# Two-layer compressed interaction network with ReLU and per-sample sums

A Trainium2 kernel in raw Bass, and a series of changes to it. Each change is traced through the code, then its result is given.

The kernel walks 128 chunks of 512 columns (eight samples of 64 dims), four per loop body, with layer 0 running three chunks ahead of layer 1. Vector forms field products into the four-slot ring `z`, scalar copies the rounded high parts into `zh`, gpsimd and vector subtract to obtain the low parts `zl`, and tensor accumulates weight-times-product matmuls into `out0` and `out1`. Sync loads `au` and `qv`, and copies layer 0's rectified rows from `h` into `p_sb`, from which layer 1's products are formed. Scalar applies the ReLUs and the layer 0 sums, and vector reduces `r1` into `sum1`. Each engine runs its own stream; counting semaphores such as `z_ready`, `zh_ready`, `group_done`, `layer0_done` and `h_ready` order every hand-over and every reuse of a slot or bank.

## The reference

~~~python
import numpy as np
import jax
import jax.numpy as jnp
def _softmax(x, axis=-1):
    return jax.nn.softmax(x, axis=axis)
def _gelu(x):
    return jax.nn.gelu(x, approximate=True)
def _silu(x):
    return jax.nn.silu(x)
def _sigmoid(x):
    return jax.nn.sigmoid(x)
def _layernorm(x, axis=-1, eps=1e-05):
    m = jnp.mean(x, axis=axis, keepdims=True)
    v = jnp.var(x, axis=axis, keepdims=True)
    return (x - m) / jnp.sqrt(v + eps)
def _scatter_add(tgt, idx, src, axis=0):
    return tgt.at[idx].add(src)
def _segment_sum(src, seg, n):
    return jax.ops.segment_sum(src, seg, n)
kernel_name = 'mk_rec_standalone_d1_rec_r8_06926e'
def setup_inputs(seed: int=0):
    np.random.seed(seed)
    _w = jnp.asarray
    def _rec_inputs():
        import jax
        import jax.numpy as jnp
        _rk = jax.random.key(seed)
        r_inputs = -0.000292821 + 1.00034 * jax.random.normal(jax.random.fold_in(_rk, 1), (1024, 32, 64), jnp.float32)
        return r_inputs
    r_inputs = _rec_inputs()
    def _L0_rec_setup():
        import jax, jax.numpy as jnp
        import numpy as np
        B, F_SIZE, DIM = (256, 32, 64)
        LAYER_SIZES = (128, 128)
        def _cin_forward(inputs, Ws, bs):
            batch, _, dim = inputs.shape
            x0 = inputs
            h = inputs
            finals = []
            n_layers = len(Ws)
            for i in range(n_layers):
                H = h.shape[1]
                M = x0.shape[1]
                z = jnp.einsum('bhd,bmd->bhmd', h, x0).reshape(batch, H * M, dim)
                out = jnp.einsum('bcd,oc->bod', z, Ws[i]) + bs[i][None, :, None]
                out = jax.nn.relu(out)
                size = Ws[i].shape[0]
                if i != n_layers - 1:
                    h = out[:, :size // 2, :]
                    finals.append(out[:, size // 2:, :])
                else:
                    finals.append(out)
            result = jnp.concatenate(finals, axis=1)
            return jnp.sum(result, axis=-1)
        key = jax.random.key(seed)
        k1, k2, k3 = jax.random.split(key, 3)
        inputs = jax.random.normal(k1, (B, F_SIZE, DIM), dtype=jnp.float32)
        W0 = jax.random.normal(k2, (128, F_SIZE * F_SIZE), dtype=jnp.float32) * 0.03
        b0 = jnp.zeros((128,), dtype=jnp.float32)
        W1 = jax.random.normal(k3, (128, 64 * F_SIZE), dtype=jnp.float32) * 0.03
        b1 = jnp.zeros((128,), dtype=jnp.float32)
        return {'inputs': inputs, 'W0': W0, 'b0': b0, 'W1': W1, 'b1': b1}
    _L0_rec_all = _L0_rec_setup()
    _L0_rec_in = {k: v for k, v in _L0_rec_all.items() if k in ('W0', 'b0', 'W1', 'b1')}
    del _L0_rec_all
    return {'r_inputs': r_inputs, 'L0_rec_W0': _L0_rec_in['W0'], 'L0_rec_b0': _L0_rec_in['b0'], 'L0_rec_W1': _L0_rec_in['W1'], 'L0_rec_b1': _L0_rec_in['b1']}
def reference(r_inputs, L0_rec_W0, L0_rec_b0, L0_rec_W1, L0_rec_b1):
    import jax
    import jax.numpy as jnp
    def _L0_rec_ref(inputs, W0, b0, W1, b1):
        import jax, jax.numpy as jnp
        import numpy as np
        B, F_SIZE, DIM = (256, 32, 64)
        LAYER_SIZES = (128, 128)
        def _cin_forward(inputs, Ws, bs):
            batch, _, dim = inputs.shape
            x0 = inputs
            h = inputs
            finals = []
            n_layers = len(Ws)
            for i in range(n_layers):
                H = h.shape[1]
                M = x0.shape[1]
                z = jnp.einsum('bhd,bmd->bhmd', h, x0).reshape(batch, H * M, dim)
                out = jnp.einsum('bcd,oc->bod', z, Ws[i]) + bs[i][None, :, None]
                out = jax.nn.relu(out)
                size = Ws[i].shape[0]
                if i != n_layers - 1:
                    h = out[:, :size // 2, :]
                    finals.append(out[:, size // 2:, :])
                else:
                    finals.append(out)
            result = jnp.concatenate(finals, axis=1)
            return jnp.sum(result, axis=-1)
        return _cin_forward(inputs, (W0, W1), (b0, b1))
    y = _L0_rec_ref(r_inputs, L0_rec_W0, L0_rec_b0, L0_rec_W1, L0_rec_b1)
    return y
_drawn_inputs = setup_inputs
def setup_inputs(seed=0):
    import zlib
    import numpy as np
    out = dict(_drawn_inputs(seed))
    spreads = {'L0_rec_b0': (0.0, 0.1), 'L0_rec_b1': (0.0, 0.1)}
    factors = {}
    for name, (base, spread) in spreads.items():
        noise = np.random.default_rng([zlib.crc32(name.encode()), seed]).standard_normal(out[name].shape)
        drawn = base * np.exp(spread * noise) if base else spread * noise
        out[name] = jnp.asarray(drawn.astype(out[name].dtype))
    for name, factor in factors.items():
        out[name] = (out[name] * factor).astype(out[name].dtype)
    return out
~~~

## The kernel

This version passes the check below.

~~~python
from contextlib import ExitStack
import concourse.bass as bass
from concourse import mybir
F32 = mybir.dt.float32
F32R = mybir.dt.float32r
ALU = mybir.AluOpType
ACT = mybir.ActivationFunctionType
AX_X = mybir.AxisListType.X
P = 128
N = 512
H = 64
DIM = 64
BPC = N // DIM
BODY = 4
LEAD = 3
RING = 4
GPC = 5
SPLIT1 = 3
SPLIT0 = 1
assert LEAD < BODY and (BODY * GPC) % RING == 0
PAIRS = 40
COPY1, COPY2, COPY3 = [(0, 0, 40)], [(40, 0, 24), (104, 24, 16)], [(64, 0, 40)]
def past(count, n):
    return not isinstance(count, int) or count >= n
def build(nc, fields, spread, w0, w0swap, w1, takes, b0, b1, outT):
    S = fields.shape[1]
    CHUNKS = S // N
    BATCH = S // DIM
    assert CHUNKS % BODY == 0
    with ExitStack() as ctx:
        def sb(name, shape, dt=F32):
            return ctx.enter_context(nc.sbuf_tensor(name, shape, dt))
        def ps(name, shape):
            return ctx.enter_context(nc.psum_tensor(name, shape, F32))
        def sem(name):
            return ctx.enter_context(nc.semaphore(name))
        qv = sb("qv", [P, BODY, 5, N])
        au = sb("au", [P, 2, 2, N])
        z = sb("z", [P, RING, 4, N])
        zh = sb("zh", [P, RING, SPLIT1, N], F32R)
        zl = sb("zl", [P, RING, SPLIT1, N], F32R)
        pair_h = sb("pair_h", [P, 2, N], F32R)
        pair_l = sb("pair_l", [P, N], F32R)
        h = sb("h", [H, N])
        p_sb = sb("p_sb", [P, 2, 4, N])
        r1 = sb("r1", [P, N])
        staged_w1 = p_sb[:, 0].rearrange("p i n -> p (i n)").rearrange("p (s o) -> p s o", o=P)
        staged = z[:, RING - 1].rearrange("p s n -> p (s n)").rearrange("p (s o) -> p s o", o=P)
        staged_w0, staged_w0swap = staged[:, 0:5], staged[:, 5:10]
        w0f = sb("w0f", [P, 5, P])
        w0h = sb("w0h", [P, 5, P], F32R)
        w0l = sb("w0l", [P, 5, P], F32R)
        wuv_low = sb("wuv_low", [P, P])
        wuv = sb("wuv", [P, P], F32R)
        w1f = sb("w1f", [P, 4, P])
        w1h = sb("w1h", [P, 16, P], F32R)
        w1l = sb("w1l", [P, 16, P], F32R)
        takes_sb = sb("takes_sb", [P, 2])
        b0_sb = sb("b0_sb", [P, 1])
        b1_sb = sb("b1_sb", [P, 1])
        sum0 = sb("sum0", [P, BATCH + BODY * BPC])
        sum1 = sb("sum1", [P, BATCH])
        p_ps = ps("p_ps", [P, 4, N])
        au_ps = ps("au_ps", [P, 2, N])
        out0 = ps("out0", [P, N])
        out1 = ps("out1", [P, N])
        w0_loaded = sem("w0_loaded")
        w1_loaded = sem("w1_loaded")
        qv_loaded = [sem(f"qv_loaded{s}") for s in range(BODY)]
        au_loaded = [sem(f"au_loaded{s}") for s in range(BODY)]
        w0f_ready = sem("w0f_ready")
        w0h_ready = sem("w0h_ready")
        w0l_ready = sem("w0l_ready")
        w1h_ready = sem("w1h_ready")
        w1l_ready = sem("w1l_ready")
        au_ready = sem("au_ready")
        z_ready = sem("z_ready")
        zh_ready = sem("zh_ready")
        zl1_ready = sem("zl1_ready")
        zl0_ready = sem("zl0_ready")
        pair_ready = sem("pair_ready")
        pair_h_ready = sem("pair_h_ready")
        pair_l_ready = sem("pair_l_ready")
        group_done = sem("group_done")
        layer0_done = sem("layer0_done")
        h_ready = sem("h_ready")
        p_spread = sem("p_spread")
        p_ready = sem("p_ready")
        r1_ready = sem("r1_ready")
        sum0_ready = sem("sum0_ready")
        sum1_ready = sem("sum1_ready")
        stored = sem("stored")
        block = ctx.enter_context(nc.Block())
        def is_last(c, n=1):
            return isinstance(c, int) and c >= CHUNKS - n
        def leads(c):
            return LEAD + (min(c, CHUNKS - LEAD) if isinstance(c, int) else c)
        def group1(c, j):
            return 4 * c + leads(c) + j
        def slot1(c, k, j):
            return (group1(c, j) if isinstance(c, int) else k * GPC + LEAD + j) % RING
        def group0(c):
            return c if isinstance(c, int) and c < LEAD else c * GPC + 4 - 4 * LEAD
        def slot0(c, k):
            return (group0(c) if isinstance(c, int) else k * GPC + 4 - 4 * LEAD) % RING
        def run(eng, chunk):
            for k in range(BODY):
                chunk(k, k)
            with eng.Fori(BODY, CHUNKS - BODY, BODY) as base:
                for k in range(BODY):
                    chunk(base + k, k)
            for k in range(BODY):
                chunk(CHUNKS - BODY + k, k)
        def next_(k, n=1):
            return (k + n) % BODY
        @block.sync
        def _(sp):
            def load_au(c, k):
                if past(c, 2):
                    sp.wait_ge(au_ready, c - 1)
                sp.dma_start(au[:, k % 2], spread[0:2, :, bass.ds(c * N, N)].rearrange("a p n -> p a n")).then_inc(au_loaded[k], 16)
            def load_qv(c, k):
                if past(c, BODY):
                    sp.wait_ge(z_ready, (c - BODY) * GPC + LEAD + 4)
                sp.dma_start(qv[:, k, 0:4], bass.AP(fields.tensor, c * N, [[0, 16], [4 * S, 8], [S, 4], [1, N]])).then_inc(qv_loaded[k], 16)
                sp.dma_start(qv[:, k, 4], spread[2, :, bass.ds(c * N, N)]).then_inc(qv_loaded[k], 16)
            def spread_h(c, k):
                sp.wait_ge(h_ready, c + 1)
                for i in range(4):
                    sp.dma_start(p_sb[:, k % 2, i], h[i:H:4].unsqueeze(1).to_broadcast([H // 4, 8, N])).then_inc(p_spread, 16)
            def chunk(c, k):
                if not is_last(c):
                    load_au(c + 1, next_(k))
                if not past(c, LEAD):
                    load_qv(c, k)
                if isinstance(c, int) and c == 2:
                    sp.wait_ge(w1l_ready, 1)
                if past(c, 2):
                    spread_h(c - 2, next_(k, -2))
                if past(c, LEAD):
                    load_qv(c, k)
            sp.dma_start(staged_w0, w0).then_inc(w0_loaded, 16)
            sp.dma_start(staged_w0swap, w0swap).then_inc(w0_loaded, 16)
            load_au(0, 0)
            run(sp, chunk)
            spread_h(CHUNKS - 2, BODY - 2)
            spread_h(CHUNKS - 1, BODY - 1)
            sp.wait_ge(sum0_ready, CHUNKS)
            sp.wait_ge(sum1_ready, CHUNKS)
            sp.dma_start(outT[0:64, :], sum0[H:P, 0:BATCH]).then_inc(stored, 16)
            sp.dma_start(outT[64:192, :], sum1[:, :]).then_inc(stored, 16)
            sp.wait_ge(stored, 32)
        @block.scalar
        def _(act):
            act.dma_start(takes_sb[:], takes).then_inc(w0_loaded, 16)
            act.dma_start(b0_sb[:], b0).then_inc(w0_loaded, 16)
            def fetch(c, k):
                act.wait_ge(au_loaded[k], 16 * (c // BODY + 1))
                if past(c, 1):
                    act.wait_ge(pair_l_ready, 2 * c)
                nc.scalar.activation(au_ps[:], au[:, k % 2], ACT.Copy).then_inc(au_ready, 1)
            def high(group, slot, split):
                act.wait_ge(z_ready, group + 1)
                nc.scalar.activation(zh[:, slot, 0:split], z[:, slot, 0:split], ACT.Copy).then_inc(zh_ready, 1)
            def high1(c, k, i):
                high(group1(c, i), slot1(c, k, i), SPLIT1)
            def high0(c, k):
                high(group0(c), slot0(c, k), SPLIT0)
            def high_pair(c):
                act.wait_ge(pair_ready, c + 1)
                if past(c, 1):
                    act.wait_ge(layer0_done, c)
                nc.scalar.activation(pair_h[:], au_ps[:], ACT.Copy).then_inc(pair_h_ready, 1)
            def relu_h(c):
                act.wait_ge(layer0_done, c + 1)
                nc.scalar.activation(h[:], out0[0:H], ACT.Relu, bias=b0_sb[0:H]).then_inc(h_ready, 1)
            def fetch_p(c, k, half):
                if half == 0:
                    act.wait_ge(p_spread, 4 * 16 * (c + 1))
                if past(c, 1):
                    act.wait_ge(z_ready, group1(c - 1, 2 * half + 1) + 1)
                some = slice(2 * half, 2 * half + 2)
                nc.scalar.activation(p_ps[:, some], p_sb[:, k % 2, some], ACT.Copy).then_inc(p_ready, 1)
            def sums0(c):
                for b in range(BPC):
                    row = out0[H:P, b * DIM:(b + 1) * DIM]
                    last = nc.scalar.activation(row, row, ACT.Relu, bias=b0_sb[H:P],
                                                accum_out=sum0[H:P, bass.ds(c * BPC + b, 1)])
                last.then_inc(sum0_ready, 1)
            def relu1(c):
                act.wait_ge(group_done, group1(c, 3) + 1)
                if past(c, 1):
                    act.wait_ge(sum1_ready, c)
                nc.scalar.activation(r1[:], out1[:], ACT.Relu, bias=b1_sb[:]).then_inc(r1_ready, 1)
            fetch(0, 0)
            act.wait_ge(w0f_ready, 1)
            nc.scalar.activation(w0h[:], w0f[:], ACT.Copy).then_inc(w0h_ready, 1)
            high0(0, 0)
            high_pair(0)
            act.wait_ge(w1_loaded, 3 * 16)
            nc.scalar.activation(w1h[:], staged_w1, ACT.Copy).then_inc(w1h_ready, 1)
            fetch(1, 1)
            high0(1, 1)
            relu_h(0)
            sums0(0)
            high_pair(1)
            fetch(2, 2)
            high0(2, 2)
            fetch_p(0, 0, 0)
            fetch_p(0, 0, 1)
            relu_h(1)
            sums0(1)
            high_pair(2)
            def chunk(c, k):
                high1(c, k, 0)
                if not is_last(c, LEAD):
                    fetch(c + LEAD, next_(k, LEAD))
                if past(c, 1):
                    relu1(c - 1)
                high1(c, k, 1)
                if not is_last(c):
                    fetch_p(c + 1, next_(k), 0)
                if not is_last(c, 2):
                    relu_h(c + 2)
                high1(c, k, 2)
                high1(c, k, 3)
                if not is_last(c, 2):
                    sums0(c + 2)
                if not is_last(c, LEAD):
                    high0(c + LEAD, next_(k, LEAD))
                    high_pair(c + LEAD)
                if not is_last(c):
                    fetch_p(c + 1, next_(k), 1)
            run(act, chunk)
            relu1(CHUNKS - 1)
        @block.gpsimd
        def _(pool):
            for dst, src in ((staged_w1, w1), (b1_sb[:], b1), (w1f[:], w1.rearrange("p (i j) o -> p i j o", i=4)[:, :, 3])):
                pool.dma_start(dst, src).then_inc(w1_loaded, 16)
            def chunk(c, k):
                for i in range(4):
                    slot = slot1(c, k, i)
                    pool.wait_ge(zh_ready, group1(c, i) + 1)
                    nc.gpsimd.tensor_tensor(zl[:, slot], z[:, slot, 0:SPLIT1], zh[:, slot].bitcast(F32), ALU.subtract).then_inc(zl1_ready, 1)
            run(pool, chunk)
        @block.vector
        def _(dve):
            def products0(c, k):
                slot = slot0(c, k)
                dve.wait_ge(qv_loaded[k], 2 * 16 * (c // BODY + 1))
                dve.wait_ge(au_ready, c + 1)
                if past(c, LEAD):
                    dve.wait_ge(group_done, group0(c) - RING + 1)
                nc.vector.tensor_tensor(z[:, slot, 0:3], au_ps[:, 0].unsqueeze(1).to_broadcast([P, 3, N]), qv[:, k, 0:3], ALU.mult).then_inc(z_ready, 1)
            def products_pair(c, k):
                dve.wait_ge(z_ready, group0(c) + 1)
                nc.vector.tensor_tensor(au_ps[:], au_ps[:], qv[:, k, 3:5], ALU.mult).then_inc(pair_ready, 1)
            def products1(c, k, i):
                slot = slot1(c, k, i)
                if i % 2 == 0:
                    dve.wait_ge(p_ready, 2 * c + i // 2 + 1)
                if past(group1(c, i), RING):
                    dve.wait_ge(group_done, group1(c, i) - RING + 1)
                nc.vector.tensor_tensor(z[:, slot], p_ps[:, i].unsqueeze(1).to_broadcast([P, 4, N]), qv[:, k, 0:4], ALU.mult).then_inc(z_ready, 1)
            def low0(c, k):
                slot = slot0(c, k)
                dve.wait_ge(zh_ready, group0(c) + 1)
                nc.vector.tensor_tensor(zl[:, slot, 0:SPLIT0], z[:, slot, 0:SPLIT0], zh[:, slot, 0:SPLIT0].bitcast(F32), ALU.subtract).then_inc(zl0_ready, 1)
            def low_pair(c):
                dve.wait_ge(pair_h_ready, c + 1)
                nc.vector.tensor_tensor(pair_h[64:64 + PAIRS, 1], au_ps[64:64 + PAIRS, 1], pair_h[64:64 + PAIRS, 1].bitcast(F32), ALU.subtract).then_inc(pair_l_ready, 1)
                nc.vector.tensor_tensor(pair_l[:], au_ps[:, 0], pair_h[:, 0].bitcast(F32), ALU.subtract).then_inc(pair_l_ready, 1)
            def sums1(c):
                dve.wait_ge(r1_ready, c + 1)
                nc.vector.tensor_reduce(sum1[:, bass.ds(c * BPC, BPC)], r1[:].rearrange("p (b d) -> p b d", d=DIM), AX_X, ALU.add).then_inc(sum1_ready, 1)
            dve.wait_ge(w0_loaded, 4 * 16)
            nc.vector.tensor_tensor(w0f[:], staged_w0, staged_w0swap, ALU.add).then_inc(w0f_ready, 1)
            products0(0, 0)
            products_pair(0, 0)
            dve.wait_ge(w0h_ready, 1)
            nc.vector.tensor_tensor(w0l[:], w0f[:], w0h[:].bitcast(F32), ALU.subtract).then_inc(w0l_ready, 1)
            dve.wait_ge(w0l_ready, 1)
            nc.vector.tensor_scalar(wuv_low[:], w0l[:, 4].bitcast(F32), takes_sb[:, 1:2], None, ALU.mult).then_inc(w0l_ready, 1)
            dve.wait_ge(w0l_ready, 2)
            nc.vector.scalar_tensor_tensor(wuv[:], w0h[:, 4].bitcast(F32), takes_sb[:, 0:1], wuv_low[:], ALU.mult, ALU.add).then_inc(w0l_ready, 1)
            low0(0, 0)
            low_pair(0)
            products0(1, 1)
            products_pair(1, 1)
            low0(1, 1)
            low_pair(1)
            products0(2, 2)
            products_pair(2, 2)
            dve.wait_ge(w1h_ready, 1)
            nc.vector.tensor_tensor(w1l[:], staged_w1, w1h[:].bitcast(F32), ALU.subtract).then_inc(w1l_ready, 1)
            def chunk(c, k):
                products1(c, k, 0)
                if not is_last(c, 2):
                    low0(c + 2, next_(k, 2))
                    low_pair(c + 2)
                products1(c, k, 1)
                products1(c, k, 2)
                products1(c, k, 3)
                if past(c, 1):
                    sums1(c - 1)
                if not is_last(c, LEAD):
                    products0(c + LEAD, next_(k, LEAD))
                    products_pair(c + LEAD, next_(k, LEAD))
            run(dve, chunk)
            sums1(CHUNKS - 1)
        @block.tensor
        def _(pe):
            def contract1(c, k, i):
                slot = slot1(c, k, i)
                if i == 0 and past(c, 1):
                    pe.wait_ge(r1_ready, c)
                pe.wait_ge(zh_ready, group1(c, i) + 1)
                for j in range(SPLIT1):
                    nc.tensor.matmul(out1[:], w1h[:, 4 * i + j], zh[:, slot, j], start=i == 0 and j == 0, stop=False)
                    nc.tensor.matmul(out1[:], w1l[:, 4 * i + j], zh[:, slot, j], start=False, stop=False)
                nc.tensor.matmul(out1[:], w1f[:, i], z[:, slot, 3], start=False, stop=False)
                pe.wait_ge(zl1_ready, 4 * c + i + 1)
                for j in range(SPLIT1):
                    last = nc.tensor.matmul(out1[:], w1h[:, 4 * i + j], zl[:, slot, j], start=False, stop=i == 3 and j == SPLIT1 - 1)
                last.then_inc(group_done, 1)
            def contract0(c, k):
                slot = slot0(c, k)
                if past(c, 1):
                    pe.wait_ge(h_ready, c)
                    pe.wait_ge(sum0_ready, c)
                pe.wait_ge(zh_ready, group0(c) + 1)
                for j in range(SPLIT0):
                    nc.tensor.matmul(out0[:], w0h[:, j], zh[:, slot, j], start=j == 0, stop=False)
                    nc.tensor.matmul(out0[:], w0l[:, j], zh[:, slot, j], start=False, stop=False)
                for j in range(SPLIT0, 3):
                    nc.tensor.matmul(out0[:], w0f[:, j], z[:, slot, j], start=False, stop=False)
                pe.wait_ge(pair_h_ready, c + 1)
                nc.tensor.matmul(out0[:], w0h[:, 3], pair_h[:, 0], start=False, stop=False)
                nc.tensor.matmul(out0[:], w0l[:, 3], pair_h[:, 0], start=False, stop=False)
                pe.wait_ge(zl0_ready, c + 1)
                for j in range(SPLIT0):
                    last = nc.tensor.matmul(out0[:], w0h[:, j], zl[:, slot, j], start=False, stop=False)
                last.then_inc(group_done, 1)
                pe.wait_ge(pair_l_ready, 2 * (c + 1))
                nc.tensor.matmul(out0[:], w0h[:, 3], pair_l[:], start=False, stop=False)
                nc.tensor.matmul(out0[:], wuv[:], pair_h[:, 1], start=False, stop=True).then_inc(layer0_done, 1)
            pe.wait_ge(w0h_ready, 1)
            pe.wait_ge(w0l_ready, 3)
            for c in range(LEAD):
                contract0(c, c)
            pe.wait_ge(w1_loaded, 3 * 16)
            pe.wait_ge(w1h_ready, 1)
            pe.wait_ge(w1l_ready, 1)
            def chunk(c, k):
                for i in range(4):
                    contract1(c, k, i)
                if not is_last(c, LEAD):
                    contract0(c + LEAD, next_(k, LEAD))
            run(pe, chunk)
def kernel(r_inputs, L0_rec_W0, L0_rec_b0, L0_rec_W1, L0_rec_b1):
    import numpy as np
    import concourse.bacc as bacc
    from concourse.bass_utils import run_bass_kernel_spmd
    x = np.asarray(r_inputs)
    B, M, D = x.shape
    fields = np.ascontiguousarray(np.transpose(x, (1, 0, 2))).reshape(M, B * D)
    pairs = np.array([(4 * k + i, 4 * k + j) for k in range(4) for i in range(4) for j in range(i, 4)])
    s, i, mb = (t.reshape(-1) for t in np.meshgrid(np.arange(4), np.arange(4), np.arange(8), indexing="ij"))
    block = np.where(s < 3, (mb + s + 1) % 8, 4 + mb % 4)
    fa = (4 * block + i)[:, None]
    fq = 4 * mb[:, None] + np.arange(4)[None, :]
    w0t = np.concatenate([np.asarray(L0_rec_W0).T, np.zeros((1, 128), np.float32)], axis=0)
    uv = np.zeros((P, 2), int)
    rows = np.full((P, 5), 1024)
    swapped = np.full((P, 5), 1024)
    rows[:, 0:4] = fa * 32 + fq
    swapped[:, 0:4] = np.where(block[:, None] != mb[:, None], fq * 32 + fa, 1024)
    takes = np.zeros((P, 2), np.float32)
    for part, copy in ((0, COPY1), (1, COPY2), (0, COPY3)):
        for first, pair, n in copy:
            u, v = pairs[pair:pair + n, 0], pairs[pair:pair + n, 1]
            uv[first:first + n] = pairs[pair:pair + n]
            rows[first:first + n, 4] = u * 32 + v
            swapped[first:first + n, 4] = np.where(u != v, v * 32 + u, 1024)
            takes[first:first + n, part] = 1
    w1 = np.asarray(L0_rec_W1).reshape(128, 16, 4, 8, 4).transpose(1, 3, 2, 4, 0).reshape(128, 16, 128)
    spread = fields[np.stack([fa[:, 0], uv[:, 0], uv[:, 1]])]
    arrays = {"fields": fields, "spread": spread, "w0": w0t[rows], "w0swap": w0t[swapped], "w1": w1, "takes": takes,
              "b0": np.asarray(L0_rec_b0).reshape(128, 1), "b1": np.asarray(L0_rec_b1).reshape(128, 1)}
    arrays = {name: np.ascontiguousarray(a) for name, a in arrays.items()}
    nc = bacc.Bacc("TRN2", target_bir_lowering=False, num_devices=1)
    args = [nc.dram_tensor(name, a.shape, mybir.dt.from_np(a.dtype), kind="ExternalInput").ap() for name, a in arrays.items()]
    outT = nc.dram_tensor("outT", (192, B), F32, kind="ExternalOutput").ap()
    build(nc, *args, outT)
    res = run_bass_kernel_spmd(nc, [arrays], core_ids=[0])
    return np.ascontiguousarray(res.results[0]["outT"].T)
~~~

## The check

Each version is built for the chip and then run in the instruction-level simulator with its race detector on. The run must end, and the outputs must be finite and agree with the reference within bounds. A version can fail by a data race (a PSUM bank conflict among them), a semaphore race, a deadlock, NaN or inf, wrong values, a read of memory that it has not written, or a refusal by the build. The simulator fills memory that was never written with NaN and refuses most reads of bytes that still belong to an earlier tile.

## Change 1, to the kernel above

~~~diff
--- before.py
+++ after.py
@@ -41,10 +41,10 @@
         zl = sb("zl", [P, RING, SPLIT1, N], F32R)
         pair_h = sb("pair_h", [P, 2, N], F32R)
         pair_l = sb("pair_l", [P, N], F32R)
-        h = sb("h", [H, N])
+        h = sb("h", [H, 2, N])
         p_sb = sb("p_sb", [P, 2, 4, N])
         r1 = sb("r1", [P, N])
-        staged_w1 = p_sb[:, 0].rearrange("p i n -> p (i n)").rearrange("p (s o) -> p s o", o=P)
+        staged_w1 = p_sb[:, 1].rearrange("p i n -> p (i n)").rearrange("p (s o) -> p s o", o=P)
         staged = z[:, RING - 1].rearrange("p s n -> p (s n)").rearrange("p (s o) -> p s o", o=P)
         staged_w0, staged_w0swap = staged[:, 0:5], staged[:, 5:10]
         w0f = sb("w0f", [P, 5, P])
@@ -84,7 +84,7 @@
         group_done = sem("group_done")
         layer0_done = sem("layer0_done")
         h_ready = sem("h_ready")
-        p_spread = sem("p_spread")
+        p_spread = [sem(f"p_spread{s}") for s in range(2)]
         p_ready = sem("p_ready")
         r1_ready = sem("r1_ready")
         sum0_ready = sem("sum0_ready")
@@ -127,13 +127,13 @@
             def spread_h(c, k):
                 sp.wait_ge(h_ready, c + 1)
                 for i in range(4):
-                    sp.dma_start(p_sb[:, k % 2, i], h[i:H:4].unsqueeze(1).to_broadcast([H // 4, 8, N])).then_inc(p_spread, 16)
-            def chunk(c, k):
+                    sp.dma_start(p_sb[:, k % 2, i], h[i:H:4, k % 2].unsqueeze(1).to_broadcast([H // 4, 8, N])).then_inc(p_spread[k % 2], 16)
+            def chunk(c, k):
+                if not past(c, LEAD):
+                    load_qv(c, k)
                 if not is_last(c):
                     load_au(c + 1, next_(k))
-                if not past(c, LEAD):
-                    load_qv(c, k)
-                if isinstance(c, int) and c == 2:
+                if isinstance(c, int) and c == 3:
                     sp.wait_ge(w1l_ready, 1)
                 if past(c, 2):
                     spread_h(c - 2, next_(k, -2))
@@ -171,12 +171,12 @@
                 if past(c, 1):
                     act.wait_ge(layer0_done, c)
                 nc.scalar.activation(pair_h[:], au_ps[:], ACT.Copy).then_inc(pair_h_ready, 1)
-            def relu_h(c):
+            def relu_h(c, k):
                 act.wait_ge(layer0_done, c + 1)
-                nc.scalar.activation(h[:], out0[0:H], ACT.Relu, bias=b0_sb[0:H]).then_inc(h_ready, 1)
+                nc.scalar.activation(h[:, k % 2], out0[0:H], ACT.Relu, bias=b0_sb[0:H]).then_inc(h_ready, 1)
             def fetch_p(c, k, half):
                 if half == 0:
-                    act.wait_ge(p_spread, 4 * 16 * (c + 1))
+                    act.wait_ge(p_spread[k % 2], 4 * 16 * (c // 2 + 1))
                 if past(c, 1):
                     act.wait_ge(z_ready, group1(c - 1, 2 * half + 1) + 1)
                 some = slice(2 * half, 2 * half + 2)
@@ -197,20 +197,20 @@
             nc.scalar.activation(w0h[:], w0f[:], ACT.Copy).then_inc(w0h_ready, 1)
             high0(0, 0)
             high_pair(0)
+            fetch(1, 1)
+            high0(1, 1)
+            relu_h(0, 0)
+            high_pair(1)
+            sums0(0)
+            fetch(2, 2)
+            high0(2, 2)
             act.wait_ge(w1_loaded, 3 * 16)
             nc.scalar.activation(w1h[:], staged_w1, ACT.Copy).then_inc(w1h_ready, 1)
-            fetch(1, 1)
-            high0(1, 1)
-            relu_h(0)
-            sums0(0)
-            high_pair(1)
-            fetch(2, 2)
-            high0(2, 2)
+            relu_h(1, 1)
+            sums0(1)
+            high_pair(2)
             fetch_p(0, 0, 0)
             fetch_p(0, 0, 1)
-            relu_h(1)
-            sums0(1)
-            high_pair(2)
             def chunk(c, k):
                 high1(c, k, 0)
                 if not is_last(c, LEAD):
@@ -220,12 +220,11 @@
                 high1(c, k, 1)
                 if not is_last(c):
                     fetch_p(c + 1, next_(k), 0)
-                if not is_last(c, 2):
-                    relu_h(c + 2)
                 high1(c, k, 2)
                 high1(c, k, 3)
                 if not is_last(c, 2):
                     sums0(c + 2)
+                    relu_h(c + 2, next_(k, 2))
                 if not is_last(c, LEAD):
                     high0(c + LEAD, next_(k, LEAD))
                     high_pair(c + LEAD)
@@ -235,6 +234,7 @@
             relu1(CHUNKS - 1)
         @block.gpsimd
         def _(pool):
+            pool.wait_ge(qv_loaded[0], 2 * 16)
             for dst, src in ((staged_w1, w1), (b1_sb[:], b1), (w1f[:], w1.rearrange("p (i j) o -> p i j o", i=4)[:, :, 3])):
                 pool.dma_start(dst, src).then_inc(w1_loaded, 16)
             def chunk(c, k):
@@ -275,14 +275,14 @@
                 nc.vector.tensor_reduce(sum1[:, bass.ds(c * BPC, BPC)], r1[:].rearrange("p (b d) -> p b d", d=DIM), AX_X, ALU.add).then_inc(sum1_ready, 1)
             dve.wait_ge(w0_loaded, 4 * 16)
             nc.vector.tensor_tensor(w0f[:], staged_w0, staged_w0swap, ALU.add).then_inc(w0f_ready, 1)
-            products0(0, 0)
-            products_pair(0, 0)
             dve.wait_ge(w0h_ready, 1)
             nc.vector.tensor_tensor(w0l[:], w0f[:], w0h[:].bitcast(F32), ALU.subtract).then_inc(w0l_ready, 1)
             dve.wait_ge(w0l_ready, 1)
             nc.vector.tensor_scalar(wuv_low[:], w0l[:, 4].bitcast(F32), takes_sb[:, 1:2], None, ALU.mult).then_inc(w0l_ready, 1)
             dve.wait_ge(w0l_ready, 2)
             nc.vector.scalar_tensor_tensor(wuv[:], w0h[:, 4].bitcast(F32), takes_sb[:, 0:1], wuv_low[:], ALU.mult, ALU.add).then_inc(w0l_ready, 1)
+            products0(0, 0)
+            products_pair(0, 0)
             low0(0, 0)
             low_pair(0)
             products0(1, 1)
@@ -293,9 +293,11 @@
             products_pair(2, 2)
             dve.wait_ge(w1h_ready, 1)
             nc.vector.tensor_tensor(w1l[:], staged_w1, w1h[:].bitcast(F32), ALU.subtract).then_inc(w1l_ready, 1)
+            low0(2, 2)
+            low_pair(2)
             def chunk(c, k):
                 products1(c, k, 0)
-                if not is_last(c, 2):
+                if past(c, 1) and not is_last(c, 2):
                     low0(c + 2, next_(k, 2))
                     low_pair(c + 2)
                 products1(c, k, 1)
~~~

The change double-buffers h, splits p_spread by parity, stages w1 in p_sb[:, 1], reorders the preamble, and issues relu_h(c + 2) after sums0(c + 2) at the end of the scalar chunk. Two things are to be checked: whether sums0(c + 2) touches out0[H:P] only after layer0_done counts that chunk, and whether staged_w1 is fully read before spread_h(1) writes p_sb[:, 1].

`sums0(c)` contains no wait; its eight activations read and rewrite `out0[H:P, ...]`. In the kernel above, `relu_h(c + 2)` stood earlier in the chunk, so its `act.wait_ge(layer0_done, c + 1)` covered `sums0(c + 2)` as well. Here that wait is issued after the sums.

In chunk 0, of the waits ahead of `sums0(2)`, two reach furthest on tensor: `high_pair(2)` saw `layer0_done` 2, and `high1(0, k, 3)` saw `z_ready` 7. The latter follows `products1(0, k, 3)`, which waited for `group_done` 3. `contract0(2)` raises `group_done` to 3 on its `zl` matmul, then issues two more into `out0`, with `pair_l` and with `wuv`; only the last raises `layer0_done` to 3. Scalar may therefore read partitions 64-127 while those matmuls write the same 2 KiB bank, which the Trainium skill's PSUM page calls a collision.

`staged_w1` is read for `w1h` and `w1l`, and sync waits for `w1l_ready` at `c == 3` before `spread_h(1)`. That place holds; the unordered `out0` read decides.

Verdict: it fails with a data race.

Result: the version failed with a data race.

~~~text
PsumBankConflict: PSUM bank conflict (core 0): Activation READ(out0) and the earlier PE WRITE(out0) both use PSUM bank 6, partitions 64-95, and nothing orders them: the earlier instruction is PE instruction #27 and engine Activation is only synchronized with PE instructions through #25. Two engines may not access one 2048-byte PSUM bank within the same 32-partition quadrant at the same time, reads included and whether or not their bytes overlap (here partitions 0-127 on PE and 64-127 on Activation): the bank is one single-ported RAM per partition and the hardware does not arbitrate. On trn2 the NEFF runs to completion and NRT reports TRAINIUM_NC_ERROR_TYPE_PSUM_COLLISION (NRT_EXEC_COMPLETED_WITH_ERR, code 1004), a colliding read can return corrupted data and a colliding Activation or DVE write is mostly dropped; measured for every pairing of a PE write, an Activation read or write and a DVE read or write in one block, clean across quadrants and across banks. Order the two with a semaphore wait, or put them on different banks. (neuron-cc's scheduler fences such pairs, in a pass concourse does not run; Tile serializes the accesses to each PSUM bank.)
[cut]
~~~

## Change 2, to the kernel above

This one passes the check and is taken as given; some later changes start from it.

~~~diff
--- before.py
+++ after.py
@@ -41,10 +41,10 @@
         zl = sb("zl", [P, RING, SPLIT1, N], F32R)
         pair_h = sb("pair_h", [P, 2, N], F32R)
         pair_l = sb("pair_l", [P, N], F32R)
-        h = sb("h", [H, N])
+        h = sb("h", [H, 2, N])
         p_sb = sb("p_sb", [P, 2, 4, N])
         r1 = sb("r1", [P, N])
-        staged_w1 = p_sb[:, 0].rearrange("p i n -> p (i n)").rearrange("p (s o) -> p s o", o=P)
+        staged_w1 = p_sb[:, 1].rearrange("p i n -> p (i n)").rearrange("p (s o) -> p s o", o=P)
         staged = z[:, RING - 1].rearrange("p s n -> p (s n)").rearrange("p (s o) -> p s o", o=P)
         staged_w0, staged_w0swap = staged[:, 0:5], staged[:, 5:10]
         w0f = sb("w0f", [P, 5, P])
@@ -84,7 +84,7 @@
         group_done = sem("group_done")
         layer0_done = sem("layer0_done")
         h_ready = sem("h_ready")
-        p_spread = sem("p_spread")
+        p_spread = [sem(f"p_spread{s}") for s in range(2)]
         p_ready = sem("p_ready")
         r1_ready = sem("r1_ready")
         sum0_ready = sem("sum0_ready")
@@ -127,13 +127,13 @@
             def spread_h(c, k):
                 sp.wait_ge(h_ready, c + 1)
                 for i in range(4):
-                    sp.dma_start(p_sb[:, k % 2, i], h[i:H:4].unsqueeze(1).to_broadcast([H // 4, 8, N])).then_inc(p_spread, 16)
+                    sp.dma_start(p_sb[:, k % 2, i], h[i:H:4, k % 2].unsqueeze(1).to_broadcast([H // 4, 8, N])).then_inc(p_spread[k % 2], 16)
             def chunk(c, k):
+                if not past(c, LEAD):
+                    load_qv(c, k)
                 if not is_last(c):
                     load_au(c + 1, next_(k))
-                if not past(c, LEAD):
-                    load_qv(c, k)
-                if isinstance(c, int) and c == 2:
+                if isinstance(c, int) and c == 3:
                     sp.wait_ge(w1l_ready, 1)
                 if past(c, 2):
                     spread_h(c - 2, next_(k, -2))
@@ -171,12 +171,12 @@
                 if past(c, 1):
                     act.wait_ge(layer0_done, c)
                 nc.scalar.activation(pair_h[:], au_ps[:], ACT.Copy).then_inc(pair_h_ready, 1)
-            def relu_h(c):
+            def relu_h(c, k):
                 act.wait_ge(layer0_done, c + 1)
-                nc.scalar.activation(h[:], out0[0:H], ACT.Relu, bias=b0_sb[0:H]).then_inc(h_ready, 1)
+                nc.scalar.activation(h[:, k % 2], out0[0:H], ACT.Relu, bias=b0_sb[0:H]).then_inc(h_ready, 1)
             def fetch_p(c, k, half):
                 if half == 0:
-                    act.wait_ge(p_spread, 4 * 16 * (c + 1))
+                    act.wait_ge(p_spread[k % 2], 4 * 16 * (c // 2 + 1))
                 if past(c, 1):
                     act.wait_ge(z_ready, group1(c - 1, 2 * half + 1) + 1)
                 some = slice(2 * half, 2 * half + 2)
@@ -197,20 +197,20 @@
             nc.scalar.activation(w0h[:], w0f[:], ACT.Copy).then_inc(w0h_ready, 1)
             high0(0, 0)
             high_pair(0)
+            fetch(1, 1)
+            high0(1, 1)
+            relu_h(0, 0)
+            high_pair(1)
+            sums0(0)
+            fetch(2, 2)
+            high0(2, 2)
             act.wait_ge(w1_loaded, 3 * 16)
             nc.scalar.activation(w1h[:], staged_w1, ACT.Copy).then_inc(w1h_ready, 1)
-            fetch(1, 1)
-            high0(1, 1)
-            relu_h(0)
-            sums0(0)
-            high_pair(1)
-            fetch(2, 2)
-            high0(2, 2)
+            relu_h(1, 1)
+            sums0(1)
+            high_pair(2)
             fetch_p(0, 0, 0)
             fetch_p(0, 0, 1)
-            relu_h(1)
-            sums0(1)
-            high_pair(2)
             def chunk(c, k):
                 high1(c, k, 0)
                 if not is_last(c, LEAD):
@@ -221,7 +221,7 @@
                 if not is_last(c):
                     fetch_p(c + 1, next_(k), 0)
                 if not is_last(c, 2):
-                    relu_h(c + 2)
+                    relu_h(c + 2, next_(k, 2))
                 high1(c, k, 2)
                 high1(c, k, 3)
                 if not is_last(c, 2):
@@ -235,6 +235,7 @@
             relu1(CHUNKS - 1)
         @block.gpsimd
         def _(pool):
+            pool.wait_ge(qv_loaded[0], 2 * 16)
             for dst, src in ((staged_w1, w1), (b1_sb[:], b1), (w1f[:], w1.rearrange("p (i j) o -> p i j o", i=4)[:, :, 3])):
                 pool.dma_start(dst, src).then_inc(w1_loaded, 16)
             def chunk(c, k):
@@ -275,14 +276,14 @@
                 nc.vector.tensor_reduce(sum1[:, bass.ds(c * BPC, BPC)], r1[:].rearrange("p (b d) -> p b d", d=DIM), AX_X, ALU.add).then_inc(sum1_ready, 1)
             dve.wait_ge(w0_loaded, 4 * 16)
             nc.vector.tensor_tensor(w0f[:], staged_w0, staged_w0swap, ALU.add).then_inc(w0f_ready, 1)
-            products0(0, 0)
-            products_pair(0, 0)
             dve.wait_ge(w0h_ready, 1)
             nc.vector.tensor_tensor(w0l[:], w0f[:], w0h[:].bitcast(F32), ALU.subtract).then_inc(w0l_ready, 1)
             dve.wait_ge(w0l_ready, 1)
             nc.vector.tensor_scalar(wuv_low[:], w0l[:, 4].bitcast(F32), takes_sb[:, 1:2], None, ALU.mult).then_inc(w0l_ready, 1)
             dve.wait_ge(w0l_ready, 2)
             nc.vector.scalar_tensor_tensor(wuv[:], w0h[:, 4].bitcast(F32), takes_sb[:, 0:1], wuv_low[:], ALU.mult, ALU.add).then_inc(w0l_ready, 1)
+            products0(0, 0)
+            products_pair(0, 0)
             low0(0, 0)
             low_pair(0)
             products0(1, 1)
@@ -293,12 +294,15 @@
             products_pair(2, 2)
             dve.wait_ge(w1h_ready, 1)
             nc.vector.tensor_tensor(w1l[:], staged_w1, w1h[:].bitcast(F32), ALU.subtract).then_inc(w1l_ready, 1)
+            low0(2, 2)
+            low_pair(2)
             def chunk(c, k):
                 products1(c, k, 0)
-                if not is_last(c, 2):
+                if past(c, 1) and not is_last(c, 2):
                     low0(c + 2, next_(k, 2))
+                products1(c, k, 1)
+                if past(c, 1) and not is_last(c, 2):
                     low_pair(c + 2)
-                products1(c, k, 1)
                 products1(c, k, 2)
                 products1(c, k, 3)
                 if past(c, 1):
~~~

## Change 3, on top of change 2

~~~diff
--- before.py
+++ after.py
@@ -235,7 +235,6 @@
             relu1(CHUNKS - 1)
         @block.gpsimd
         def _(pool):
-            pool.wait_ge(qv_loaded[0], 2 * 16)
             for dst, src in ((staged_w1, w1), (b1_sb[:], b1), (w1f[:], w1.rearrange("p (i j) o -> p i j o", i=4)[:, :, 3])):
                 pool.dma_start(dst, src).then_inc(w1_loaded, 16)
             def chunk(c, k):
@@ -300,13 +299,12 @@
                 products1(c, k, 0)
                 if past(c, 1) and not is_last(c, 2):
                     low0(c + 2, next_(k, 2))
+                    low_pair(c + 2)
                 products1(c, k, 1)
-                if past(c, 1) and not is_last(c, 2):
-                    low_pair(c + 2)
+                if past(c, 1):
+                    sums1(c - 1)
                 products1(c, k, 2)
                 products1(c, k, 3)
-                if past(c, 1):
-                    sums1(c - 1)
                 if not is_last(c, LEAD):
                     products0(c + LEAD, next_(k, LEAD))
                     products_pair(c + LEAD, next_(k, LEAD))
~~~

The change drops gpsimd's wait on qv_loaded[0] before its weight loads, puts low_pair ahead of products1(c, k, 1), and moves sums1 to just after that call. Two things are to be checked: whether sums1(c - 1)'s wait on r1_ready is met without needing products1(c, k, 2), and whether the loads into staged_w1, b1_sb and w1f need no ordering after qv_loaded[0].

`sums1(c - 1)` waits for `r1_ready` c, raised by `relu1(c - 1)` in scalar chunk c. Ahead of that stand `high1(c, k, 0)`, which needs `products1(c, k, 0)`, and `fetch(c + LEAD)`, which needs `pair_l_ready` 2(c+3). `low_pair(c + 2)` now gives that count before `products1(c, k, 1)`. `relu1(c - 1)` itself needs `group_done` 5c+2 (one less in chunk 127), from `contract1(c - 1, k, 3)`, whose `zh` and `zl` come from chunk c-1, and `sum1_ready` c-1, from `sums1(c - 2)` one vector chunk earlier. Everything needed is issued before the new position, so `products1(c, k, 2)` can follow.

The three gpsimd loads write `p_sb[:, 1]`, `b1_sb` and `w1f`, none of which overlaps `qv`. They count on `w1_loaded` alone, 3 * 16. Scalar waits for 48 before reading `staged_w1` and, later, `b1_sb`; vector reads `staged_w1` after `w1h_ready`; tensor waits for 48 before using `w1f`. The next writer of `p_sb[:, 1]` is `spread_h(1)`, behind sync's wait for `w1l_ready`. The dropped wait ordered no shared bytes, since gpsimd never reads `qv`.

Verdict: it passes the check.

Result: the version passed the check.

## Change 4, on top of change 2

~~~diff
--- before.py
+++ after.py
@@ -220,12 +220,13 @@
                 high1(c, k, 1)
                 if not is_last(c):
                     fetch_p(c + 1, next_(k), 0)
-                if not is_last(c, 2):
-                    relu_h(c + 2, next_(k, 2))
                 high1(c, k, 2)
                 high1(c, k, 3)
                 if not is_last(c, 2):
+                    relu_h(c + 2, next_(k, 2))
                     sums0(c + 2)
+                high1(c, k, 2)
+                high1(c, k, 3)
                 if not is_last(c, LEAD):
                     high0(c + LEAD, next_(k, LEAD))
                     high_pair(c + LEAD)
@@ -300,9 +301,8 @@
                 products1(c, k, 0)
                 if past(c, 1) and not is_last(c, 2):
                     low0(c + 2, next_(k, 2))
+                    low_pair(c + 2)
                 products1(c, k, 1)
-                if past(c, 1) and not is_last(c, 2):
-                    low_pair(c + 2)
                 products1(c, k, 2)
                 products1(c, k, 3)
                 if past(c, 1):
~~~

The change moves relu_h(c + 2) to just before sums0(c + 2), adds high1(c, k, 2) and high1(c, k, 3) after sums0, and puts low_pair ahead of products1(c, k, 1). Two things are to be checked: whether relu_h(c + 2) raises h_ready without a cyclic wait, and whether zh_ready's count matches the group numbers that low0, gpsimd and tensor wait for.

`relu_h(c + 2)` waits for `layer0_done` c+3, from `contract0(c + 2)`. That needs `h_ready` and `sum0_ready` c+2, raised in scalar chunk c-1 or the preamble, and `low_pair(c + 2)`, which vector issues before `products1(c, k, 1)`. The `high1` calls ahead of it need no `relu_h(c + 2)`, so `h_ready` rises without a circle.

The original `high1(c, k, 2)` and `high1(c, k, 3)` remain, so both run twice. In chunk 0 `zh_ready` goes from 3 to 7 for groups 3 to 6. The repeated `high1(0, k, 2)` then writes `zh[:, 1]` again. Its only wait, `z_ready` 6, was met before the first copy. `contract1(0, k, 2)` was released at `zh_ready` 6 and reads that slot for its `w1h` and `w1l` matmuls. Scalar's last word from tensor is `layer0_done` 3, the end of `contract0(2)`, ahead of every `contract1`. The write is unordered against those reads.

The count is wrong too: that repeat raises it to 8, releasing `low0(3)` before `high0(3)` writes. This fault follows, since the racing write must finish before the count reaches 8.

Verdict: it fails with a data race.

Result: the version failed with a data race.

~~~text
RaceCondition: Single-core race (core 0)
WRITE(zh) without proper synchronization with prior op READ(zh) which is PE instruction #49, but this WRITE is only synchronized with PE instructions through #27.
Prior Instruction I-1749 :  PE Matmult out=[dt.float32@out1_set:[[512, 128], [1, 512]]] in=[dt.float32r@zh_set+1536:[[6144, 128], [1, 512]], dt.float32r@w1l_set+1024:[[2048, 128], [1, 128]]] start_tensor_calc=False stop_tensor_calc=False tile_size=(128, 128) tile_position=(0, 0) 
Current Instruction I-327 : ACT Activation wait:S[z_ready]>=6 out=[dt.float32r@zh_set+1536:[[6144, 128], [1, 1536]]] in=[dt.float32@z_set+2048:[[8192, 128], [1, 1536]], 0, 1, 0] func=ActivationFunctionType.Copy  update:S[zh_ready]++1
~~~

## Change 5, on top of change 2

This one passes the check and is taken as given; a later change starts from it.

~~~diff
--- before.py
+++ after.py
@@ -220,11 +220,10 @@
                 high1(c, k, 1)
                 if not is_last(c):
                     fetch_p(c + 1, next_(k), 0)
-                if not is_last(c, 2):
-                    relu_h(c + 2, next_(k, 2))
                 high1(c, k, 2)
                 high1(c, k, 3)
                 if not is_last(c, 2):
+                    relu_h(c + 2, next_(k, 2))
                     sums0(c + 2)
                 if not is_last(c, LEAD):
                     high0(c + LEAD, next_(k, LEAD))
@@ -300,9 +299,8 @@
                 products1(c, k, 0)
                 if past(c, 1) and not is_last(c, 2):
                     low0(c + 2, next_(k, 2))
+                    low_pair(c + 2)
                 products1(c, k, 1)
-                if past(c, 1) and not is_last(c, 2):
-                    low_pair(c + 2)
                 products1(c, k, 2)
                 products1(c, k, 3)
                 if past(c, 1):
~~~

## Change 6, on top of change 2

~~~diff
--- before.py
+++ after.py
@@ -16,7 +16,7 @@
 RING = 4
 GPC = 5
 SPLIT1 = 3
-SPLIT0 = 1
+SPLIT0 = (2, 1, 2, 1)
 assert LEAD < BODY and (BODY * GPC) % RING == 0
 PAIRS = 40
 COPY1, COPY2, COPY3 = [(0, 0, 40)], [(40, 0, 24), (104, 24, 16)], [(64, 0, 40)]
@@ -165,7 +165,7 @@
             def high1(c, k, i):
                 high(group1(c, i), slot1(c, k, i), SPLIT1)
             def high0(c, k):
-                high(group0(c), slot0(c, k), SPLIT0)
+                high(group0(c), slot0(c, k), SPLIT0[k])
             def high_pair(c):
                 act.wait_ge(pair_ready, c + 1)
                 if past(c, 1):
@@ -266,7 +266,7 @@
             def low0(c, k):
                 slot = slot0(c, k)
                 dve.wait_ge(zh_ready, group0(c) + 1)
-                nc.vector.tensor_tensor(zl[:, slot, 0:SPLIT0], z[:, slot, 0:SPLIT0], zh[:, slot, 0:SPLIT0].bitcast(F32), ALU.subtract).then_inc(zl0_ready, 1)
+                nc.vector.tensor_tensor(zl[:, slot, 0:SPLIT0[k]], z[:, slot, 0:SPLIT0[k]], zh[:, slot, 0:SPLIT0[k]].bitcast(F32), ALU.subtract).then_inc(zl0_ready, 1)
             def low_pair(c):
                 dve.wait_ge(pair_h_ready, c + 1)
                 nc.vector.tensor_tensor(pair_h[64:64 + PAIRS, 1], au_ps[64:64 + PAIRS, 1], pair_h[64:64 + PAIRS, 1].bitcast(F32), ALU.subtract).then_inc(pair_l_ready, 1)
@@ -300,9 +300,8 @@
                 products1(c, k, 0)
                 if past(c, 1) and not is_last(c, 2):
                     low0(c + 2, next_(k, 2))
+                    low_pair(c + 2)
                 products1(c, k, 1)
-                if past(c, 1) and not is_last(c, 2):
-                    low_pair(c + 2)
                 products1(c, k, 2)
                 products1(c, k, 3)
                 if past(c, 1):
@@ -333,16 +332,16 @@
                     pe.wait_ge(h_ready, c)
                     pe.wait_ge(sum0_ready, c)
                 pe.wait_ge(zh_ready, group0(c) + 1)
-                for j in range(SPLIT0):
+                for j in range(SPLIT0[k]):
                     nc.tensor.matmul(out0[:], w0h[:, j], zh[:, slot, j], start=j == 0, stop=False)
                     nc.tensor.matmul(out0[:], w0l[:, j], zh[:, slot, j], start=False, stop=False)
-                for j in range(SPLIT0, 3):
+                for j in range(SPLIT0[k], 3):
                     nc.tensor.matmul(out0[:], w0f[:, j], z[:, slot, j], start=False, stop=False)
                 pe.wait_ge(pair_h_ready, c + 1)
                 nc.tensor.matmul(out0[:], w0h[:, 3], pair_h[:, 0], start=False, stop=False)
                 nc.tensor.matmul(out0[:], w0l[:, 3], pair_h[:, 0], start=False, stop=False)
                 pe.wait_ge(zl0_ready, c + 1)
-                for j in range(SPLIT0):
+                for j in range(SPLIT0[k]):
                     last = nc.tensor.matmul(out0[:], w0h[:, j], zl[:, slot, j], start=False, stop=False)
                 last.then_inc(group_done, 1)
                 pe.wait_ge(pair_l_ready, 2 * (c + 1))
~~~

The change makes SPLIT0 a tuple indexed by k, so chunks 0 and 2 of each body split two planes, and puts low_pair(c + 2) ahead of products1(c, k, 1). Two things are to be checked: whether high0, low0 and contract0 get the same k for one chunk, and whether the second plane of zl[:, slot] is free when low0 writes it.

`run` passes k as the chunk number modulo 4, since `base` steps by 4 and `CHUNKS - BODY` is 124. The preambles call `high0`, `low0` and `contract0` with (0, 0), (1, 1), (2, 2). In the loop, `high0` and `contract0` receive `next_(k, LEAD)` for chunk c+3, and `low0` receives `next_(k, 2)` for c+2; each equals the chunk modulo 4. All three therefore pick the same `SPLIT0[k]`, and tensor's `range(SPLIT0[k], 3)` gives the remaining planes `w0f`, so planes 0 to 2 are each covered.

`zl` and `zh` hold `SPLIT1` = 3 planes per slot, so plane 1 exists. `low0(c + 2)` writes the slot of group 5c+2, whose previous user is group 5c-2, `contract1(c - 1, k, 0)`. Its last `zl` matmul raises `group_done` to 5c-1, the count `products0(c + 2)` waited for on vector before `low0`. Groups 0 to 2 are first uses. The next gpsimd write follows a product gated by this group's `group_done`, still raised on the last `zl` matmul. The plane is free each time.

Verdict: it passes the check.

Result: the version passed the check.

## Change 7, on top of change 5

~~~diff
--- before.py
+++ after.py
@@ -220,8 +220,6 @@
                 high1(c, k, 1)
                 if not is_last(c):
                     fetch_p(c + 1, next_(k), 0)
-                high1(c, k, 2)
-                high1(c, k, 3)
                 if not is_last(c, 2):
                     relu_h(c + 2, next_(k, 2))
                     sums0(c + 2)
~~~

The change removes the calls high1(c, k, 2) and high1(c, k, 3) that stand before relu_h(c + 2) in the scalar chunk. Two things are to be checked: whether relu_h(c + 2)'s wait on layer0_done can be met where it now stands, and whether zh and zh_ready still cover every group that gpsimd and contract1 consume.

`relu_h(2)` in chunk 0 waits for `layer0_done` 3, from `contract0(2)` in tensor's preamble. Its inputs include `h_ready` 2, `sum0_ready` 2 and `low_pair(2)`, all issued before either loop starts. The wait is met, and scalar goes on through `sums0(2)` to `high0(3)`.

`zh_ready` stands at 3 after the preamble and reaches 5 with `high1(0, k, 0)` and `high1(0, k, 1)`. No other call copies groups 5 and 6. `high0(3)` waits for `z_ready` 8, which vector supplies once `contract1(0, k, 0)` brings `group_done` to 4. It writes group 7 into `zh[:, 3, 0:1]` and raises `zh_ready` to 6. That is the count gpsimd and `contract1(0, k, 2)` take for group 5, in slot 5 % 4 = 1.

Slot 1 was written only by `high0(1, 1)`, with `SPLIT0` = 1, so planes 1 and 2 hold nothing. gpsimd's subtract reads all of `zh[:, slot]` and tensor's j loop reads planes 0 to 2, so both are released onto unwritten bytes. Each chunk of the steady loop has three increments for five groups.

Verdict: it reads memory that it has not written, or goes out of bounds.

Result: the version read memory that it had not written, or went out of bounds.

~~~text
RuntimeError: Attempt to read data for sbuf tensor zh (id: 9) accessed memory that's uninitialized
~~~
